# A change to a kernel

A Trainium2 kernel in raw Bass. Each change is traced through the code before it is run; then its result is given, and at the end why.

## The kernel

This version passes the check below.

~~~python
import concourse.bass as bass
from concourse import mybir
from contextlib import ExitStack
fp32 = mybir.dt.float32
i32 = mybir.dt.int32
ALU = mybir.AluOpType
ACT = mybir.ActivationFunctionType
LN_EPS = 1e-5
PI = 3.14159265358979
PI_BELOW = 3.1415925
TWO_PI = (6.28125, 1.9350051879882812e-3, 3.0199159819388e-7)
ROUND = 12582912.0
def conditioned_residual_stack(
    nc: bass.Bass,
    xT: bass.AP,
    subject: bass.AP,
    category: bass.AP,
    language: bass.AP,
    delta_t: bass.AP,
    W0T: bass.AP,
    b0: bass.AP,
    amp_tok: bass.AP,
    freq_tok: bass.AP,
    W2: bass.AP,
    b2: bass.AP,
    W1: bass.AP,
    b1T: bass.AP,
    Wup: bass.AP,
    bup: bass.AP,
    gamma: bass.AP,
    beta: bass.AP,
    out: bass.AP,
):
    B, P, C, N = xT.shape
    S, D = b0.shape
    K = b2.shape[0]
    L, A = b1T.shape[1], b1T.shape[0]
    U = 4
    YB = 4
    LAST = B - 1
    ctx = ExitStack()
    with ctx:
        def sb(name, shape, dt=fp32):
            return ctx.enter_context(nc.sbuf_tensor(name, shape, dt))
        def pb(name, shape):
            return ctx.enter_context(nc.psum_tensor(name, shape, fp32))
        def sem(name):
            return ctx.enter_context(nc.semaphore(name))
        w0_sb = sb("w0_sb", [P, S * C * D])
        w1_sb = sb("w1_sb", [P, L * C * A])
        wup_sb = sb("wup_sb", [A, L * D])
        b0_sb = sb("b0_sb", [P, S * D])
        gamma_sb = sb("gamma_sb", [P, L * D])
        beta_sb = sb("beta_sb", [P, L * D])
        b1_sb = sb("b1_sb", [A, L])
        ids = sb("ids", [1, 3 * B], i32)
        ident = sb("ident", [P, P])
        signed_swap = sb("signed_swap", [N, N])
        cos1 = sb("cos1", [N, B])
        sin1 = sb("sin1", [N, B])
        x_in = [sb(f"x_in{i}", [P, C * N]) for i in range(2)]
        w2_in = [sb(f"w2_in{i}", [P, C * D]) for i in range(2)]
        b2_in = [sb(f"b2_in{i}", [P, D]) for i in range(2)]
        x1 = sb("x1", [N, D])
        diag = sb("diag", [N, N])
        mix = [sb(f"mix{i}", [N, N]) for i in range(2)]
        x2T = sb("x2T", [P, C * N])
        x3 = [sb(f"x3_{i}", [N, D]) for i in range(2)]
        x3beta = [sb(f"x3beta{i}", [N, D]) for i in range(2)]
        x3T = sb("x3T", [P, C * N])
        h = sb("h", [N, A])
        hT = [sb(f"hT{i}", [A, N]) for i in range(2)]
        yb = [sb(f"yb{i}", [N, D]) for i in range(YB)]
        stats = sb("stats", [N, 6])
        mean_var = sb("mean_var", [N, 2])
        var_eps = sb("var_eps", [N, 1])
        eps = sb("eps", [N, 1])
        minus_half = sb("minus_half", [N, 1])
        rstd = sb("rstd", [N, 1])
        dt_sb = x1[:, 0:B]
        ang = x1[:, B:2 * B]
        turns = x1[:, 2 * B:3 * B]
        angle_sin = x1[:, 3 * B:4 * B]
        angle_cos = x3[0][:, 0:B]
        power = x3[0][:, B:2 * B]
        sine = x3[0][:, 2 * B:3 * B]
        cosine = x3[0][:, 3 * B:4 * B]
        cols = stats[:, 0:2]
        ps_l0 = pb("ps_l0", [N, D])
        ps_mix = pb("ps_mix", [P, C * N])
        ps_l2 = pb("ps_l2", [N, D])
        ps_x3T = pb("ps_x3T", [P, C * N])
        ps_h = pb("ps_h", [N, A])
        ps_hT = pb("ps_hT", [A, N])
        ps_up = pb("ps_up", [N, D])
        ids_loaded = sem("ids_loaded")
        small_loaded = sem("small_loaded")
        w0_loaded = sem("w0_loaded")
        b0_loaded = sem("b0_loaded")
        l3_loaded = sem("l3_loaded")
        x_loaded = [sem(f"x_loaded{i}") for i in range(2)]
        w2_loaded = [sem(f"w2_loaded{i}") for i in range(2)]
        b2_loaded = [sem(f"b2_loaded{i}") for i in range(2)]
        yb_loaded = [sem(f"yb_loaded{i}") for i in range(YB)]
        out_stored = [sem(f"out_stored{i}") for i in range(YB)]
        zeroed = sem("zeroed")
        consts_made = sem("consts_made")
        w0_folded = sem("w0_folded")
        power_made = sem("power_made")
        chained = sem("chained")
        angles_reduced = sem("angles_reduced")
        trig_made = sem("trig_made")
        coef_made = sem("coef_made")
        l0_done = sem("l0_done")
        mix_done = sem("mix_done")
        l2_done = sem("l2_done")
        x3T_done = sem("x3T_done")
        h_done = sem("h_done")
        hT_done = sem("hT_done")
        up_done = sem("up_done")
        x1_made = sem("x1_made")
        diag_made = sem("diag_made")
        mix_made = sem("mix_made")
        x2T_made = sem("x2T_made")
        w2_folded = sem("w2_folded")
        x3_made = sem("x3_made")
        x3T_made = sem("x3T_made")
        h_made = sem("h_made")
        hT_made = sem("hT_made")
        x3bias_made = sem("x3bias_made")
        x3beta_made = sem("x3beta_made")
        y_made = sem("y_made")
        stats_made = sem("stats_made")
        mean_made = sem("mean_made")
        var_eps_made = sem("var_eps_made")
        rstd_made = sem("rstd_made")
        scaled_made = sem("scaled_made")
        out_made = sem("out_made")
        block = ctx.enter_context(nc.Block())
        def subject_of(eng, s):
            return eng.value_load(ids[0:1, bass.ds(s, 1)], min_val=0, max_val=S - 1)
        def category_of(eng, s):
            return eng.value_load(ids[0:1, bass.ds(B + s, 1)], min_val=0, max_val=K - 1)
        def language_of(eng, s):
            return eng.value_load(ids[0:1, bass.ds(2 * B + s, 1)], min_val=0, max_val=L - 1)
        def diagonal_of(tile):
            return bass.AP(tile[:, :].tensor, 0, [[C * D, P], [D + P, C], [1, P]])
        def over_samples(eng, step):
            for s in range(U):
                step(s, s, s)
            with nc.Fori(U, B - U, U, engines=[eng.engine]) as i:
                for j in range(U):
                    step(i + j, U, j)
            for j in range(U):
                step(B - U + j, B - U + j, j)
        @block.sync
        def _(sp):
            for n, row in enumerate((subject, category, language)):
                sp.dma_start(ids[0:1, n * B:(n + 1) * B], row).then_inc(ids_loaded, 16)
            sp.dma_start(dt_sb, delta_t.partition_broadcast(N)).then_inc(small_loaded, 16)
            sp.dma_start(cols[:, 0:1], amp_tok).then_inc(small_loaded, 16)
            sp.dma_start(cols[:, 1:2], freq_tok).then_inc(small_loaded, 16)
            sp.dma_start(x_in[0][:, :], xT[0].rearrange("p c n -> p (c n)")).then_inc(x_loaded[0], 16)
            sp.dma_start(b0_sb[:, :], b0.rearrange("s d -> (s d)").partition_broadcast(P)).then_inc(b0_loaded, 16)
            sp.dma_start(w0_sb[:, :], W0T.rearrange("p s c d -> p (s c d)")).then_inc(w0_loaded, 16)
            sp.wait_ge(ids_loaded, 48)
            def step(s, k, j):
                cat = category_of(sp, s)
                if k >= 2:
                    sp.wait_ge(l2_done, s - 1)
                sp.dma_start(w2_in[j % 2][:, :], W2[bass.ds(cat, 1)].rearrange("o p c d -> p (o c d)"))\
                    .then_inc(w2_loaded[j % 2], 16)
                if k >= 2:
                    sp.wait_ge(x3_made, s - 1)
                sp.dma_start(b2_in[j % 2][:, :], b2[bass.ds(cat, 1)].rearrange("o d -> (o d)").partition_broadcast(P))\
                    .then_inc(b2_loaded[j % 2], 16)
                if k == 0:
                    for dst, src in ((w1_sb, W1.rearrange("p l c a -> p (l c a)")),
                                     (wup_sb, Wup.rearrange("p l d -> p (l d)")),
                                     (b1_sb, b1T),
                                     (gamma_sb, gamma.rearrange("l d -> (l d)").partition_broadcast(P)),
                                     (beta_sb, beta.rearrange("l d -> (l d)").partition_broadcast(P))):
                        sp.dma_start(dst[:, :], src).then_inc(l3_loaded, 16)
                if k >= YB:
                    sp.wait_ge(out_made, s - YB + 1)
                    sp.dma_start(out[bass.ds(s - YB, 1)].rearrange("o n d -> n (o d)"), yb[j % YB][:, :])\
                        .then_inc(out_stored[j % YB], 16)
                if k < LAST:
                    if k >= 1:
                        sp.wait_ge(l0_done, s)
                    sp.dma_start(x_in[(j + 1) % 2][:, :], xT[bass.ds(s + 1, 1)].rearrange("o p c n -> p (o c n)"))\
                        .then_inc(x_loaded[(j + 1) % 2], 16)
                lang = language_of(sp, s)
                if k >= YB:
                    sp.wait_ge(out_stored[j % YB], (s - j) * (16 // YB))
                sp.dma_start(yb[j % YB][:, :], bup[bass.ds(lang, 1)].rearrange("o d -> (o d)").partition_broadcast(P))\
                    .then_inc(yb_loaded[j % YB], 16)
            over_samples(sp, step)
            for s in range(B - YB, B):
                sp.wait_ge(out_made, s + 1)
                sp.dma_start(out[s], yb[s % YB][:, :]).then_inc(out_stored[s % YB], 16)
            for b in range(YB):
                sp.wait_ge(out_stored[b], 16 * (B // YB))
        @block.gpsimd
        def _(pool):
            pool.memset(ident[:, :], 0.0).then_inc(zeroed, 1)
            pool.memset(signed_swap[:, :], 0.0).then_inc(zeroed, 1)
            pool.memset(minus_half[:, :], -0.5).then_inc(zeroed, 1)
            pool.memset(eps[:, :], LN_EPS).then_inc(zeroed, 1)
            pool.wait_ge(zeroed, 4)
            pool.affine_select(out=ident[:, :], in_=ident[:, :], compare_op=ALU.not_equal, fill=1.0,
                               base=0, pattern=[[-1, P]], channel_multiplier=1).then_inc(consts_made, 1)
            pairs = signed_swap[:, :].rearrange("p (f e) -> p e f", e=2)
            pool.affine_select(out=pairs[:, 1], in_=pairs[:, 1], compare_op=ALU.not_equal, fill=1.0,
                               base=0, pattern=[[-2, N // 2]], channel_multiplier=1).then_inc(consts_made, 1)
            pool.affine_select(out=pairs[:, 0], in_=pairs[:, 0], compare_op=ALU.not_equal, fill=-1.0,
                               base=-1, pattern=[[-2, N // 2]], channel_multiplier=1).then_inc(consts_made, 1)
            pool.wait_ge(small_loaded, 48)
            pool.tensor_tensor(power, cols[:, 0:1].broadcast_to([N, B]), dt_sb, ALU.pow).then_inc(power_made, 1)
            pool.wait_ge(consts_made, 3)
            w0_v = w0_sb[:, :].rearrange("p (s c d) -> p s c d", s=S, c=C)
            for c in range(C):
                blk = w0_v[:, :, c, c * P:(c + 1) * P]
                if c == 0:
                    pool.wait_ge(w0_loaded, 16)
                pool.tensor_tensor(blk, blk, ident[:, :].unsqueeze(1).broadcast_to([P, S, P]), ALU.add)\
                    .then_inc(w0_folded, 1)
            pool.wait_ge(l3_loaded, 80)
            def fold(s, k, j):
                diagonal = diagonal_of(w2_in[j % 2])
                pool.wait_ge(w2_loaded[j % 2], (s - j) * 8 + 16 * (j // 2) + 16)
                pool.tensor_tensor(diagonal, diagonal, ident[:, :].unsqueeze(1).broadcast_to([P, C, P]), ALU.add)\
                    .then_inc(w2_folded, 1)
            def inverse_deviation(s):
                pool.wait_ge(mean_made, s + 1)
                pool.tensor_tensor(var_eps[:, :], mean_var[:, 1:2], eps[:, :], ALU.add).then_inc(var_eps_made, 1)
                pool.wait_ge(var_eps_made, s + 1)
                pool.tensor_tensor(rstd[:, :], var_eps[:, :], minus_half[:, :], ALU.pow).then_inc(rstd_made, 1)
            fold(0, 0, 0)
            def step(s, k, j):
                if k < LAST:
                    fold(s + 1, k + 1, j + 1)
                lang = language_of(pool, s)
                pool.wait_ge(yb_loaded[j % YB], (s - j) * (16 // YB) + 16)
                pool.wait_ge(x3_made, s + 1)
                pool.tensor_tensor(yb[j % YB][:, :], x3[j % 2][:, :], yb[j % YB][:, :], ALU.add)\
                    .then_inc(x3bias_made, 1)
                if k >= 2:
                    pool.wait_ge(out_made, s - 1)
                pool.tensor_tensor(x3beta[j % 2][:, :], x3[j % 2][:, :], beta_sb[:, bass.ds(lang * D, D)], ALU.add)\
                    .then_inc(x3beta_made, 1)
                if k >= 1:
                    inverse_deviation(s - 1)
            over_samples(pool, step)
            inverse_deviation(LAST)
        @block.scalar
        def _(act):
            act.wait_ge(angles_reduced, 1)
            act.activation(sine, angle_sin, ACT.Sin).then_inc(trig_made, 1)
            act.wait_ge(angles_reduced, 2)
            act.activation(cosine, angle_cos, ACT.Sin).then_inc(trig_made, 1)
            act.wait_ge(coef_made, 2)
            act.wait_ge(consts_made, 3)
            act.wait_ge(l3_loaded, 80)
            def make_diag(s, k):
                if k >= 1:
                    act.wait_ge(mix_made, s)
                act.activation(diag[:, :], ident[:, :], ACT.Copy, scale=cos1[:, bass.ds(s, 1)])\
                    .then_inc(diag_made, 1)
            def evacuate_mix(s, k):
                act.wait_ge(mix_done, s + 1)
                if k >= 1:
                    act.wait_ge(l2_done, s)
                act.activation(x2T[:, :], ps_mix[:, :], ACT.Copy).then_inc(x2T_made, 1)
            make_diag(0, 0)
            evacuate_mix(0, 0)
            def step(s, k, j):
                if k < LAST:
                    make_diag(s + 1, k + 1)
                act.wait_ge(x3T_done, s + 1)
                if k >= 1:
                    act.wait_ge(h_done, s)
                act.activation(x3T[:, :], ps_x3T[:, :], ACT.Copy).then_inc(x3T_made, 1)
                if k < LAST:
                    evacuate_mix(s + 1, k + 1)
                lang = language_of(act, s)
                act.wait_ge(hT_done, s + 1)
                if k >= 2:
                    act.wait_ge(up_done, s - 1)
                act.activation(hT[j % 2][:, :], ps_hT[:, :], ACT.Relu, bias=b1_sb[:, bass.ds(lang, 1)])\
                    .then_inc(hT_made, 1)
            over_samples(act, step)
        @block.vector
        def _(dve):
            chain = [0]
            def link(ins):
                chain[0] += 1
                ins.then_inc(chained, 1)
                dve.wait_ge(chained, chain[0])
            dve.wait_ge(small_loaded, 48)
            link(dve.tensor_scalar(ang, dt_sb, cols[:, 1:2], None, ALU.mult))
            for red, shift in ((angle_sin, 0.0), (angle_cos, 0.25)):
                link(dve.tensor_scalar(turns, ang, 0.5 / PI, shift, ALU.mult, ALU.add))
                link(dve.tensor_scalar(turns, turns, ROUND, None, ALU.add))
                link(dve.tensor_scalar(turns, turns, ROUND, None, ALU.subtract))
                link(dve.scalar_tensor_tensor(out=red, in0=turns, scalar=-TWO_PI[0], in1=ang,
                                              op0=ALU.mult, op1=ALU.add))
                for part in TWO_PI[1:]:
                    link(dve.scalar_tensor_tensor(out=red, in0=turns, scalar=-part, in1=red,
                                                  op0=ALU.mult, op1=ALU.add))
                link(dve.tensor_scalar(red, red, shift * 2 * PI, None, ALU.add))
                dve.tensor_scalar(red, red, PI_BELOW, -PI_BELOW, ALU.min, ALU.max).then_inc(angles_reduced, 1)
            dve.wait_ge(power_made, 1)
            dve.wait_ge(trig_made, 2)
            dve.tensor_tensor(sin1[:, :], power, sine, ALU.mult).then_inc(coef_made, 1)
            link(dve.tensor_tensor(cosine, power, cosine, ALU.mult))
            dve.tensor_scalar(cos1[:, :], cosine, 1.0, None, ALU.add).then_inc(coef_made, 1)
            dve.wait_ge(coef_made, 2)
            dve.wait_ge(consts_made, 3)
            dve.wait_ge(b0_loaded, 16)
            dve.wait_ge(l3_loaded, 80)
            def make_mix(s, k, j):
                dve.wait_ge(diag_made, s + 1)
                if k >= 2:
                    dve.wait_ge(mix_done, s - 1)
                dve.scalar_tensor_tensor(out=mix[j % 2][:, :], in0=signed_swap[:, :], scalar=sin1[:, bass.ds(s, 1)],
                                         in1=diag[:, :], op0=ALU.mult, op1=ALU.add).then_inc(mix_made, 1)
            def finish_l0(s, k):
                sub = subject_of(dve, s)
                dve.wait_ge(l0_done, s + 1)
                if k >= 1:
                    dve.wait_ge(mix_done, s)
                dve.tensor_tensor(x1[:, :], ps_l0[:, :], b0_sb[:, bass.ds(sub * D, D)], ALU.add).then_inc(x1_made, 1)
            def finish_l2(s, k, j):
                dve.wait_ge(b2_loaded[j % 2], (s - j) * 8 + 16 * (j // 2) + 16)
                dve.wait_ge(l2_done, s + 1)
                if k >= 2:
                    dve.wait_ge(x3T_done, s - 1)
                    dve.wait_ge(x3beta_made, s - 1)
                dve.tensor_tensor(x3[j % 2][:, :], ps_l2[:, :], b2_in[j % 2][:, :], ALU.add).then_inc(x3_made, 1)
            def finish_h(s, k):
                dve.wait_ge(h_done, s + 1)
                if k >= 1:
                    dve.wait_ge(hT_done, s)
                dve.tensor_copy(h[:, :], ps_h[:, :]).then_inc(h_made, 1)
            def normalise(s, j):
                lang = language_of(dve, s)
                y = yb[j % YB]
                dve.wait_ge(up_done, s + 1)
                dve.wait_ge(x3bias_made, s + 1)
                dve.tensor_tensor(y[:, :], ps_up[:, :], y[:, :], ALU.add).then_inc(y_made, 1)
                dve.wait_ge(y_made, s + 1)
                dve.bn_stats(stats[:, :], y[:, :]).then_inc(stats_made, 1)
                dve.wait_ge(coef_made, 2)
                dve.wait_ge(stats_made, s + 1)
                dve.bn_aggr(mean_var[:, :], stats[:, :]).then_inc(mean_made, 1)
                dve.wait_ge(mean_made, s + 1)
                dve.scalar_tensor_tensor(out=y[:, :], in0=y[:, :], scalar=mean_var[:, 0:1],
                                         in1=gamma_sb[:, bass.ds(lang * D, D)],
                                         op0=ALU.subtract, op1=ALU.mult).then_inc(scaled_made, 1)
                dve.wait_ge(rstd_made, s + 1)
                dve.wait_ge(scaled_made, s + 1)
                dve.wait_ge(x3beta_made, s + 1)
                dve.scalar_tensor_tensor(out=y[:, :], in0=y[:, :], scalar=rstd[:, 0:1], in1=x3beta[j % 2][:, :],
                                         op0=ALU.mult, op1=ALU.add).then_inc(out_made, 1)
            make_mix(0, 0, 0)
            finish_l0(0, 0)
            def step(s, k, j):
                finish_l2(s, k, j)
                if k < LAST:
                    make_mix(s + 1, k + 1, j + 1)
                    finish_l0(s + 1, k + 1)
                finish_h(s, k)
                if k >= 1:
                    normalise(s - 1, j - 1)
            over_samples(dve, step)
            normalise(LAST, LAST)
        @block.tensor
        def _(pe):
            def l0(s, k, j, sub, chunks):
                if chunks[0] == 0:
                    pe.wait_ge(x_loaded[j % 2], (s - j) * 8 + 16 * (j // 2) + 16)
                    if k >= 1:
                        pe.wait_ge(x1_made, s)
                for c in chunks:
                    mm = pe.matmul(ps_l0[:, :], x_in[j % 2][:, c * N:(c + 1) * N],
                                   w0_sb[:, bass.ds(sub * (C * D) + c * D, D)], start=(c == 0), stop=(c == C - 1))
                if chunks[-1] == C - 1:
                    mm.then_inc(l0_done, 1)
            def rotate(s, k, j):
                pe.wait_ge(x1_made, s + 1)
                pe.wait_ge(mix_made, s + 1)
                if k >= 1:
                    pe.wait_ge(x2T_made, s)
                for c in range(C):
                    mm = pe.matmul(ps_mix[:, c * N:(c + 1) * N], x1[:, c * P:(c + 1) * P], mix[j % 2][:, :],
                                   start=True, stop=True)
                mm.then_inc(mix_done, 1)
            def l2(s, k, j):
                pe.wait_ge(x2T_made, s + 1)
                pe.wait_ge(w2_folded, s + 1)
                if k >= 1:
                    pe.wait_ge(x3_made, s)
                for c in range(C):
                    mm = pe.matmul(ps_l2[:, :], x2T[:, c * N:(c + 1) * N], w2_in[j % 2][:, c * D:(c + 1) * D],
                                   start=(c == 0), stop=(c == C - 1))
                mm.then_inc(l2_done, 1)
            def transpose_x3(s, k, j):
                pe.wait_ge(x3_made, s + 1)
                if k >= 1:
                    pe.wait_ge(x3T_made, s)
                for c in range(C):
                    mm = pe.transpose(ps_x3T[:, c * N:(c + 1) * N], x3[j % 2][:, c * P:(c + 1) * P], ident[:, :])
                mm.then_inc(x3T_done, 1)
            def down(s, k, lang):
                pe.wait_ge(x3T_made, s + 1)
                if k >= 1:
                    pe.wait_ge(h_made, s)
                for c in range(C):
                    mm = pe.matmul(ps_h[:, :], x3T[:, c * N:(c + 1) * N],
                                   w1_sb[:, bass.ds(lang * (C * A) + c * A, A)], start=(c == 0), stop=(c == C - 1))
                mm.then_inc(h_done, 1)
            def transpose_h(s, k):
                pe.wait_ge(h_made, s + 1)
                if k >= 1:
                    pe.wait_ge(hT_made, s)
                pe.transpose(ps_hT[:, :], h[:, :], ident[:, :]).then_inc(hT_done, 1)
            def up(s, k, j, lang):
                pe.wait_ge(hT_made, s + 1)
                if k >= 1:
                    pe.wait_ge(y_made, s)
                pe.matmul(ps_up[:, :], hT[j % 2][:, :], wup_sb[:, bass.ds(lang * D, D)], start=True, stop=True)\
                    .then_inc(up_done, 1)
            pe.wait_ge(ids_loaded, 48)
            pe.wait_ge(w0_folded, C)
            pe.wait_ge(consts_made, 3)
            l0(0, 0, 0, subject_of(pe, 0), range(C))
            rotate(0, 0, 0)
            l2(0, 0, 0)
            pe.wait_ge(l3_loaded, 80)
            def step(s, k, j):
                if k < LAST:
                    sub = subject_of(pe, s + 1)
                    l0(s + 1, k + 1, j + 1, sub, range(0, C // 2))
                transpose_x3(s, k, j)
                if k < LAST:
                    l0(s + 1, k + 1, j + 1, sub, range(C // 2, C))
                lang = language_of(pe, s)
                down(s, k, lang)
                if k < LAST:
                    rotate(s + 1, k + 1, j + 1)
                transpose_h(s, k)
                if k >= 1:
                    up(s - 1, k - 1, j - 1, language_of(pe, s - 1))
                if k < LAST:
                    l2(s + 1, k + 1, j + 1)
            over_samples(pe, step)
            up(LAST, LAST, LAST, language_of(pe, LAST))
def kernel(**inputs):
    import numpy as _np
    import concourse.bacc as _bacc
    from concourse import mybir as _mybir
    from concourse.bass_utils import run_bass_kernel_spmd as _run
    a = {name: _np.asarray(v) for name, v in inputs.items()}
    x = a["x"]
    B, N, D = x.shape
    P = 128
    C = D // P
    def feature_major(w):
        n, _, cols = w.shape
        return w.reshape(n, C, P, cols).transpose(0, 2, 1, 3)
    arrays = {
        "xT": feature_major(x.transpose(0, 2, 1)),
        "subject": a["itok_B_0_7"].reshape(1, B),
        "category": a["itok_B_0_63"].reshape(1, B),
        "language": a["itok_B_0_8"].reshape(1, B),
        "delta_t": a["condB_deltat"].reshape(1, B),
        "W0T": feature_major(a["L0_cond_weight"].transpose(0, 2, 1)).transpose(1, 0, 2, 3),
        "b0": a["L0_cond_bias"],
        "amp_tok": _np.repeat(a["L1_cond_amplitudes"], 2).reshape(N, 1),
        "freq_tok": _np.repeat(a["L1_cond_frequencies"], 2).reshape(N, 1),
        "W2": feature_major(a["L2_cond_W"]),
        "b2": a["L2_cond_b"],
        "W1": feature_major(a["L3_cond_W1"]).transpose(1, 0, 2, 3),
        "b1T": a["L3_cond_b1"].transpose(1, 0),
        "Wup": a["L3_cond_W2"].transpose(1, 0, 2),
        "bup": a["L3_cond_b2"],
        "gamma": a["L3_cond_gamma"],
        "beta": a["L3_cond_beta"],
    }
    nc = _bacc.Bacc("TRN2", target_bir_lowering=False, num_devices=1,
                     dynamic_dma_scratch_size=1024)
    args = []
    for name in arrays:
        arrays[name] = _np.ascontiguousarray(arrays[name])
        args.append(nc.dram_tensor(name, arrays[name].shape, _mybir.dt.from_np(arrays[name].dtype),
                                   kind="ExternalInput").ap())
    args.append(nc.dram_tensor("out", (B, N, D), fp32, kind="ExternalOutput").ap())
    conditioned_residual_stack(nc, *args)
    r = _run(nc, [arrays], core_ids=[0])
    return r.results[0]["out"]
~~~

## The check

Each version is built for the chip and then run in the instruction-level simulator with its race detector on. The run must end, and the outputs must be finite and agree with the reference within bounds. A version can fail by a data race, a semaphore race, a deadlock, NaN or inf, wrong values, a read of memory that it has not written, or a refusal by the build. The simulator fills memory that was never written with NaN and refuses most reads of bytes that still belong to an earlier tile.

## Change 1, to the kernel above

~~~diff
--- before.py
+++ after.py
@@ -2,6 +2,7 @@
 from concourse import mybir
 from contextlib import ExitStack
 fp32 = mybir.dt.float32
+fp32r = mybir.dt.float32r
 i32 = mybir.dt.int32
 ALU = mybir.AluOpType
 ACT = mybir.ActivationFunctionType
@@ -36,7 +37,7 @@
     K = b2.shape[0]
     L, A = b1T.shape[1], b1T.shape[0]
     U = 4
-    YB = 4
+    YB = 2
     LAST = B - 1
     ctx = ExitStack()
     with ctx:
@@ -53,23 +54,25 @@
         gamma_sb = sb("gamma_sb", [P, L * D])
         beta_sb = sb("beta_sb", [P, L * D])
         b1_sb = sb("b1_sb", [A, L])
-        ids = sb("ids", [1, 3 * B], i32)
+        ids = sb("ids", [3, B], i32)
         ident = sb("ident", [P, P])
         signed_swap = sb("signed_swap", [N, N])
         cos1 = sb("cos1", [N, B])
         sin1 = sb("sin1", [N, B])
         x_in = [sb(f"x_in{i}", [P, C * N]) for i in range(2)]
         w2_in = [sb(f"w2_in{i}", [P, C * D]) for i in range(2)]
-        b2_in = [sb(f"b2_in{i}", [P, D]) for i in range(2)]
+        b2_in = sb("b2_in", [P, D])
         x1 = sb("x1", [N, D])
         diag = sb("diag", [N, N])
-        mix = [sb(f"mix{i}", [N, N]) for i in range(2)]
-        x2T = sb("x2T", [P, C * N])
+        mix = sb("mix", [N, N])
+        w2_hi = sb("w2_hi", [P, C * D], fp32r)
+        w2_lo = sb("w2_lo", [P, C * D], fp32r)
+        x2T_hi = sb("x2T_hi", [P, C * N], fp32r)
+        x2T_lo = sb("x2T_lo", [P, C * N], fp32r)
         x3 = [sb(f"x3_{i}", [N, D]) for i in range(2)]
-        x3beta = [sb(f"x3beta{i}", [N, D]) for i in range(2)]
         x3T = sb("x3T", [P, C * N])
         h = sb("h", [N, A])
-        hT = [sb(f"hT{i}", [A, N]) for i in range(2)]
+        hT = sb("hT", [A, N])
         yb = [sb(f"yb{i}", [N, D]) for i in range(YB)]
         stats = sb("stats", [N, 6])
         mean_var = sb("mean_var", [N, 2])
@@ -100,7 +103,7 @@
         l3_loaded = sem("l3_loaded")
         x_loaded = [sem(f"x_loaded{i}") for i in range(2)]
         w2_loaded = [sem(f"w2_loaded{i}") for i in range(2)]
-        b2_loaded = [sem(f"b2_loaded{i}") for i in range(2)]
+        b2_loaded = sem("b2_loaded")
         yb_loaded = [sem(f"yb_loaded{i}") for i in range(YB)]
         out_stored = [sem(f"out_stored{i}") for i in range(YB)]
         zeroed = sem("zeroed")
@@ -121,7 +124,10 @@
         x1_made = sem("x1_made")
         diag_made = sem("diag_made")
         mix_made = sem("mix_made")
-        x2T_made = sem("x2T_made")
+        x2T_hi_made = sem("x2T_hi_made")
+        x2T_lo_made = sem("x2T_lo_made")
+        w2_hi_made = sem("w2_hi_made")
+        w2_lo_made = sem("w2_lo_made")
         w2_folded = sem("w2_folded")
         x3_made = sem("x3_made")
         x3T_made = sem("x3T_made")
@@ -140,15 +146,16 @@
         def subject_of(eng, s):
             return eng.value_load(ids[0:1, bass.ds(s, 1)], min_val=0, max_val=S - 1)
         def category_of(eng, s):
-            return eng.value_load(ids[0:1, bass.ds(B + s, 1)], min_val=0, max_val=K - 1)
+            return eng.value_load(ids[1:2, bass.ds(s, 1)], min_val=0, max_val=K - 1)
         def language_of(eng, s):
-            return eng.value_load(ids[0:1, bass.ds(2 * B + s, 1)], min_val=0, max_val=L - 1)
+            return eng.value_load(ids[2:3, bass.ds(s, 1)], min_val=0, max_val=L - 1)
         def diagonal_of(tile):
             return bass.AP(tile[:, :].tensor, 0, [[C * D, P], [D + P, C], [1, P]])
+        halves = (slice(0, C * D // 2), slice(C * D // 2, C * D))
         def over_samples(eng, step):
             for s in range(U):
                 step(s, s, s)
-            with nc.Fori(U, B - U, U, engines=[eng.engine]) as i:
+            with nc.Fori(U, B - 2 * U + 1, U, engines=[eng.engine]) as i:
                 for j in range(U):
                     step(i + j, U, j)
             for j in range(U):
@@ -156,49 +163,66 @@
         @block.sync
         def _(sp):
             for n, row in enumerate((subject, category, language)):
-                sp.dma_start(ids[0:1, n * B:(n + 1) * B], row).then_inc(ids_loaded, 16)
+                sp.dma_start(ids[n:n + 1, :], row).then_inc(ids_loaded, 16)
             sp.dma_start(dt_sb, delta_t.partition_broadcast(N)).then_inc(small_loaded, 16)
             sp.dma_start(cols[:, 0:1], amp_tok).then_inc(small_loaded, 16)
             sp.dma_start(cols[:, 1:2], freq_tok).then_inc(small_loaded, 16)
-            sp.dma_start(x_in[0][:, :], xT[0].rearrange("p c n -> p (c n)")).then_inc(x_loaded[0], 16)
             sp.dma_start(b0_sb[:, :], b0.rearrange("s d -> (s d)").partition_broadcast(P)).then_inc(b0_loaded, 16)
             sp.dma_start(w0_sb[:, :], W0T.rearrange("p s c d -> p (s c d)")).then_inc(w0_loaded, 16)
             sp.wait_ge(ids_loaded, 48)
-            def step(s, k, j):
+            def load_w2(s, k, j):
                 cat = category_of(sp, s)
                 if k >= 2:
-                    sp.wait_ge(l2_done, s - 1)
+                    sp.wait_ge(w2_lo_made, 2 * s - 2)
                 sp.dma_start(w2_in[j % 2][:, :], W2[bass.ds(cat, 1)].rearrange("o p c d -> p (o c d)"))\
                     .then_inc(w2_loaded[j % 2], 16)
+            def load_x(s, k, j):
                 if k >= 2:
-                    sp.wait_ge(x3_made, s - 1)
-                sp.dma_start(b2_in[j % 2][:, :], b2[bass.ds(cat, 1)].rearrange("o d -> (o d)").partition_broadcast(P))\
-                    .then_inc(b2_loaded[j % 2], 16)
-                if k == 0:
-                    for dst, src in ((w1_sb, W1.rearrange("p l c a -> p (l c a)")),
-                                     (wup_sb, Wup.rearrange("p l d -> p (l d)")),
-                                     (b1_sb, b1T),
-                                     (gamma_sb, gamma.rearrange("l d -> (l d)").partition_broadcast(P)),
-                                     (beta_sb, beta.rearrange("l d -> (l d)").partition_broadcast(P))):
-                        sp.dma_start(dst[:, :], src).then_inc(l3_loaded, 16)
-                if k >= YB:
-                    sp.wait_ge(out_made, s - YB + 1)
-                    sp.dma_start(out[bass.ds(s - YB, 1)].rearrange("o n d -> n (o d)"), yb[j % YB][:, :])\
-                        .then_inc(out_stored[j % YB], 16)
-                if k < LAST:
-                    if k >= 1:
-                        sp.wait_ge(l0_done, s)
-                    sp.dma_start(x_in[(j + 1) % 2][:, :], xT[bass.ds(s + 1, 1)].rearrange("o p c n -> p (o c n)"))\
-                        .then_inc(x_loaded[(j + 1) % 2], 16)
+                    sp.wait_ge(l0_done, s - 1)
+                sp.dma_start(x_in[j % 2][:, :], xT[bass.ds(s, 1)].rearrange("o p c n -> p (o c n)"))\
+                    .then_inc(x_loaded[j % 2], 16)
+            def load_b2(s, k):
+                cat = category_of(sp, s)
+                if k >= 1:
+                    sp.wait_ge(x3_made, s)
+                sp.dma_start(b2_in[:, :], b2[bass.ds(cat, 1)].rearrange("o d -> (o d)").partition_broadcast(P))\
+                    .then_inc(b2_loaded, 16)
+            def store_out(s, j):
+                sp.wait_ge(out_made, s + 1)
+                sp.dma_start(out[bass.ds(s, 1)].rearrange("o n d -> n (o d)"), yb[j % YB][:, :])\
+                    .then_inc(out_stored[j % YB], 16)
+            def load_bup(s, k, j):
                 lang = language_of(sp, s)
                 if k >= YB:
-                    sp.wait_ge(out_stored[j % YB], (s - j) * (16 // YB))
+                    sp.wait_ge(out_stored[j % YB], (s - j) * (16 // YB) + 16 * (j // YB))
                 sp.dma_start(yb[j % YB][:, :], bup[bass.ds(lang, 1)].rearrange("o d -> (o d)").partition_broadcast(P))\
                     .then_inc(yb_loaded[j % YB], 16)
+            load_x(0, 0, 0)
+            load_w2(0, 0, 0)
+            load_w2(1, 1, 1)
+            load_b2(0, 0)
+            for dst, src in ((w1_sb, W1.rearrange("p l c a -> p (l c a)")),
+                             (wup_sb, Wup.rearrange("p l d -> p (l d)")),
+                             (b1_sb, b1T),
+                             (gamma_sb, gamma.rearrange("l d -> (l d)").partition_broadcast(P)),
+                             (beta_sb, beta.rearrange("l d -> (l d)").partition_broadcast(P))):
+                sp.dma_start(dst[:, :], src).then_inc(l3_loaded, 16)
+            load_bup(0, 0, 0)
+            load_x(1, 1, 1)
+            def step(s, k, j):
+                if k < LAST:
+                    load_b2(s + 1, k + 1)
+                if k < LAST - 1:
+                    load_w2(s + 2, k + 2, j + 2)
+                if k >= YB - 1:
+                    store_out(s - YB + 1, j + 1)
+                if k < LAST - 1:
+                    load_x(s + 2, k + 2, j + 2)
+                if k < LAST:
+                    load_bup(s + 1, k + 1, j + 1)
             over_samples(sp, step)
-            for s in range(B - YB, B):
-                sp.wait_ge(out_made, s + 1)
-                sp.dma_start(out[s], yb[s % YB][:, :]).then_inc(out_stored[s % YB], 16)
+            for s in range(B - YB + 1, B):
+                store_out(s, s)
             for b in range(YB):
                 sp.wait_ge(out_stored[b], 16 * (B // YB))
         @block.gpsimd
@@ -237,18 +261,19 @@
                 pool.wait_ge(var_eps_made, s + 1)
                 pool.tensor_tensor(rstd[:, :], var_eps[:, :], minus_half[:, :], ALU.pow).then_inc(rstd_made, 1)
             fold(0, 0, 0)
+            fold(1, 1, 1)
             def step(s, k, j):
-                if k < LAST:
-                    fold(s + 1, k + 1, j + 1)
                 lang = language_of(pool, s)
                 pool.wait_ge(yb_loaded[j % YB], (s - j) * (16 // YB) + 16)
                 pool.wait_ge(x3_made, s + 1)
                 pool.tensor_tensor(yb[j % YB][:, :], x3[j % 2][:, :], yb[j % YB][:, :], ALU.add)\
                     .then_inc(x3bias_made, 1)
-                if k >= 2:
-                    pool.wait_ge(out_made, s - 1)
-                pool.tensor_tensor(x3beta[j % 2][:, :], x3[j % 2][:, :], beta_sb[:, bass.ds(lang * D, D)], ALU.add)\
+                pool.wait_ge(x3T_done, s + 1)
+                pool.wait_ge(x3bias_made, s + 1)
+                pool.tensor_tensor(x3[j % 2][:, :], x3[j % 2][:, :], beta_sb[:, bass.ds(lang * D, D)], ALU.add)\
                     .then_inc(x3beta_made, 1)
+                if k < LAST - 1:
+                    fold(s + 2, k + 2, j + 2)
                 if k >= 1:
                     inverse_deviation(s - 1)
             over_samples(pool, step)
@@ -271,11 +296,19 @@
                 act.wait_ge(mix_done, s + 1)
                 if k >= 1:
                     act.wait_ge(l2_done, s)
-                act.activation(x2T[:, :], ps_mix[:, :], ACT.Copy).then_inc(x2T_made, 1)
+                act.activation(x2T_hi[:, :], ps_mix[:, :], ACT.Copy).then_inc(x2T_hi_made, 1)
+            def round_w2(s, k, j):
+                act.wait_ge(w2_folded, s + 1)
+                if k >= 1:
+                    act.wait_ge(l2_done, s)
+                for half in halves:
+                    act.activation(w2_hi[:, half], w2_in[j % 2][:, half], ACT.Copy).then_inc(w2_hi_made, 1)
             make_diag(0, 0)
+            round_w2(0, 0, 0)
             evacuate_mix(0, 0)
             def step(s, k, j):
                 if k < LAST:
+                    round_w2(s + 1, k + 1, j + 1)
                     make_diag(s + 1, k + 1)
                 act.wait_ge(x3T_done, s + 1)
                 if k >= 1:
@@ -285,9 +318,9 @@
                     evacuate_mix(s + 1, k + 1)
                 lang = language_of(act, s)
                 act.wait_ge(hT_done, s + 1)
-                if k >= 2:
-                    act.wait_ge(up_done, s - 1)
-                act.activation(hT[j % 2][:, :], ps_hT[:, :], ACT.Relu, bias=b1_sb[:, bass.ds(lang, 1)])\
+                if k >= 1:
+                    act.wait_ge(up_done, s)
+                act.activation(hT[:, :], ps_hT[:, :], ACT.Relu, bias=b1_sb[:, bass.ds(lang, 1)])\
                     .then_inc(hT_made, 1)
             over_samples(act, step)
         @block.vector
@@ -321,9 +354,9 @@
             dve.wait_ge(l3_loaded, 80)
             def make_mix(s, k, j):
                 dve.wait_ge(diag_made, s + 1)
-                if k >= 2:
-                    dve.wait_ge(mix_done, s - 1)
-                dve.scalar_tensor_tensor(out=mix[j % 2][:, :], in0=signed_swap[:, :], scalar=sin1[:, bass.ds(s, 1)],
+                if k >= 1:
+                    dve.wait_ge(mix_done, s)
+                dve.scalar_tensor_tensor(out=mix[:, :], in0=signed_swap[:, :], scalar=sin1[:, bass.ds(s, 1)],
                                          in1=diag[:, :], op0=ALU.mult, op1=ALU.add).then_inc(mix_made, 1)
             def finish_l0(s, k):
                 sub = subject_of(dve, s)
@@ -331,13 +364,25 @@
                 if k >= 1:
                     dve.wait_ge(mix_done, s)
                 dve.tensor_tensor(x1[:, :], ps_l0[:, :], b0_sb[:, bass.ds(sub * D, D)], ALU.add).then_inc(x1_made, 1)
+            def rest_of_w2(s, k, j):
+                if k >= 1:
+                    dve.wait_ge(l2_done, s)
+                for n, half in enumerate(halves):
+                    dve.wait_ge(w2_hi_made, 2 * s + n + 1)
+                    dve.tensor_tensor(w2_lo[:, half], w2_in[j % 2][:, half], w2_hi[:, half].bitcast(fp32),
+                                      ALU.subtract).then_inc(w2_lo_made, 1)
+            def rest_of_x2T(s, k):
+                dve.wait_ge(x2T_hi_made, s + 1)
+                if k >= 1:
+                    dve.wait_ge(l2_done, s)
+                dve.tensor_tensor(x2T_lo[:, :], ps_mix[:, :], x2T_hi[:, :].bitcast(fp32), ALU.subtract)\
+                    .then_inc(x2T_lo_made, 1)
             def finish_l2(s, k, j):
-                dve.wait_ge(b2_loaded[j % 2], (s - j) * 8 + 16 * (j // 2) + 16)
+                dve.wait_ge(b2_loaded, s * 16 + 16)
                 dve.wait_ge(l2_done, s + 1)
                 if k >= 2:
-                    dve.wait_ge(x3T_done, s - 1)
-                    dve.wait_ge(x3beta_made, s - 1)
-                dve.tensor_tensor(x3[j % 2][:, :], ps_l2[:, :], b2_in[j % 2][:, :], ALU.add).then_inc(x3_made, 1)
+                    dve.wait_ge(out_made, s - 1)
+                dve.tensor_tensor(x3[j % 2][:, :], ps_l2[:, :], b2_in[:, :], ALU.add).then_inc(x3_made, 1)
             def finish_h(s, k):
                 dve.wait_ge(h_done, s + 1)
                 if k >= 1:
@@ -361,16 +406,21 @@
                 dve.wait_ge(rstd_made, s + 1)
                 dve.wait_ge(scaled_made, s + 1)
                 dve.wait_ge(x3beta_made, s + 1)
-                dve.scalar_tensor_tensor(out=y[:, :], in0=y[:, :], scalar=rstd[:, 0:1], in1=x3beta[j % 2][:, :],
+                dve.scalar_tensor_tensor(out=y[:, :], in0=y[:, :], scalar=rstd[:, 0:1], in1=x3[j % 2][:, :],
                                          op0=ALU.mult, op1=ALU.add).then_inc(out_made, 1)
             make_mix(0, 0, 0)
+            rest_of_w2(0, 0, 0)
             finish_l0(0, 0)
+            rest_of_x2T(0, 0)
             def step(s, k, j):
                 finish_l2(s, k, j)
                 if k < LAST:
+                    rest_of_w2(s + 1, k + 1, j + 1)
                     make_mix(s + 1, k + 1, j + 1)
                     finish_l0(s + 1, k + 1)
                 finish_h(s, k)
+                if k < LAST:
+                    rest_of_x2T(s + 1, k + 1)
                 if k >= 1:
                     normalise(s - 1, j - 1)
             over_samples(dve, step)
@@ -391,19 +441,25 @@
                 pe.wait_ge(x1_made, s + 1)
                 pe.wait_ge(mix_made, s + 1)
                 if k >= 1:
-                    pe.wait_ge(x2T_made, s)
+                    pe.wait_ge(x2T_lo_made, s)
                 for c in range(C):
-                    mm = pe.matmul(ps_mix[:, c * N:(c + 1) * N], x1[:, c * P:(c + 1) * P], mix[j % 2][:, :],
+                    mm = pe.matmul(ps_mix[:, c * N:(c + 1) * N], x1[:, c * P:(c + 1) * P], mix[:, :],
                                    start=True, stop=True)
                 mm.then_inc(mix_done, 1)
-            def l2(s, k, j):
-                pe.wait_ge(x2T_made, s + 1)
-                pe.wait_ge(w2_folded, s + 1)
+            def l2(s, k):
+                pe.wait_ge(x2T_hi_made, s + 1)
                 if k >= 1:
                     pe.wait_ge(x3_made, s)
-                for c in range(C):
-                    mm = pe.matmul(ps_l2[:, :], x2T[:, c * N:(c + 1) * N], w2_in[j % 2][:, c * D:(c + 1) * D],
-                                   start=(c == 0), stop=(c == C - 1))
+                for n, (x, w) in enumerate(((x2T_hi, w2_hi), (x2T_hi, w2_lo), (x2T_lo, w2_hi))):
+                    if n == 0:
+                        pe.wait_ge(w2_hi_made, 2 * s + 2)
+                    if n == 1:
+                        pe.wait_ge(w2_lo_made, 2 * s + 2)
+                    if n == 2:
+                        pe.wait_ge(x2T_lo_made, s + 1)
+                    for c in range(C):
+                        mm = pe.matmul(ps_l2[:, :], x[:, c * N:(c + 1) * N], w[:, c * D:(c + 1) * D],
+                                       start=(n == 0 and c == 0), stop=(n == 2 and c == C - 1))
                 mm.then_inc(l2_done, 1)
             def transpose_x3(s, k, j):
                 pe.wait_ge(x3_made, s + 1)
@@ -429,14 +485,14 @@
                 pe.wait_ge(hT_made, s + 1)
                 if k >= 1:
                     pe.wait_ge(y_made, s)
-                pe.matmul(ps_up[:, :], hT[j % 2][:, :], wup_sb[:, bass.ds(lang * D, D)], start=True, stop=True)\
+                pe.matmul(ps_up[:, :], hT[:, :], wup_sb[:, bass.ds(lang * D, D)], start=True, stop=True)\
                     .then_inc(up_done, 1)
             pe.wait_ge(ids_loaded, 48)
             pe.wait_ge(w0_folded, C)
             pe.wait_ge(consts_made, 3)
             l0(0, 0, 0, subject_of(pe, 0), range(C))
             rotate(0, 0, 0)
-            l2(0, 0, 0)
+            l2(0, 0)
             pe.wait_ge(l3_loaded, 80)
             def step(s, k, j):
                 if k < LAST:
@@ -453,7 +509,7 @@
                 if k >= 1:
                     up(s - 1, k - 1, j - 1, language_of(pe, s - 1))
                 if k < LAST:
-                    l2(s + 1, k + 1, j + 1)
+                    l2(s + 1, k + 1)
             over_samples(pe, step)
             up(LAST, LAST, LAST, language_of(pe, LAST))
 def kernel(**inputs):
~~~

### Trace

1. Hunks in order.
- `fp32r` is added and `YB` goes 4→2, which touches `yb`, `yb_loaded` and `out_stored`.
- `ids` becomes `[3, B]`, one row per id list.
- `b2_in`, `mix` and `hT` become single buffers, and `x3beta` is dropped. `w2_hi/lo` and `x2T_hi/lo` are added as fp32r.
- `b2_loaded` becomes a single semaphore, and four hi/lo semaphores appear.
- The `Fori` bound changes to `B - 2 * U + 1`.
- The sync queue is split into helpers, and loads are issued one step earlier.
- Pool: `fold` runs two ahead, and beta is added in place into `x3`.
- Scalar: `round_w2` is added, and `hT` waits on `up_done` s.
- Vector: `rest_of_w2` and `rest_of_x2T` are added, with changed waits in `make_mix` and `finish_l2`.
- Tensor: three-term `l2`, and `rotate` waits on `x2T_lo_made`.

2. Loop bound. For B a multiple of 4, starts 4, 8, … below B-7 end at B-8. The old bound B-4 with step 4 also ended at B-8. The trips are identical, and the tail still starts at B-4.

3. Ids. Three DMAs write rows 0, 1 and 2, and the loaders read `ids[0:1]`, `ids[1:2]` and `ids[2:3]` at column s. Every row is written before `ids_loaded` reaches 48, and the row/list pairing agrees. Whether a register load may start at partition 1 or 2 is not stated by the Trainium skill, so a small doubt stays.

4. w2 ring. `load_w2(s+2)` waits `w2_lo_made` ≥ 2s+2, that is, both halves of sample s. Each half's subtraction waited for the matching `w2_hi_made`, so the Scalar reads of `w2_in` are also finished. For s=0 the value is 2, and `rest_of_w2(0)` gives exactly 2. `fold` for sample 2 (j'=2) waits 0+16+16=32 on slot 0, the second load. For sample 5 reached from j=3 (s'=5, j'=5) it waits 0+32+16=48 on slot 1, the third load (1, 3, 5). The counts agree.

5. hi/lo tensors. `w2_hi`, `w2_lo`, `x2T_hi` and `x2T_lo` are overwritten for s+1 only after `l2_done` ≥ s+1. The PE waited on both lo semaphores before that increment, so the Vector reads of the hi tensors are covered too. `ps_mix` is read by Scalar, then by Vector after `x2T_hi_made`, so those two do not collide in the bank. The next `rotate` waits `x2T_lo_made`. The subtraction has one PSUM input and one SBUF input, which is legal for VectorE. The matmul operands are both fp32r, and `start` is set only at n=0, c=0, so one group accumulates over 3C matmuls. The split drops only lo×lo.

6. Single buffers. `b2_in` for s+1 is loaded after `x3_made` ≥ s+1, and `finish_l2` waits 16s+16, so one load is in flight at a time. `make_mix(s)` waits `mix_done` ≥ s, the last reader of `mix`. `hT` for s waits `up_done` ≥ s. All three close.

7. `x3` in place. Pool waits `x3T_done` s+1 and `x3bias_made` s+1 before overwriting. Vector's `normalise` waits `x3beta_made`, and `finish_l2(s)` waits `out_made` s-1, so sample s-2 is through. Closed.

8. Is there a cycle in the reordered queues? Pool step s runs `fold(s+2)` before `inverse_deviation(s-1)`, on which `normalise(s-1)` depends. The sync queue issues `load_w2(s+2)` before `store_out(s-1)`, and its waits are `x3_made` s+1 and `w2_lo_made` 2s+2, both from Vector work ahead of `normalise(s-1)`. `load_x(s+1)` is in sync step s-1, behind `out_made` s-1, which Vector step s-1 supplies. `l2(s)` follows `up(s-2)`, whose `hT_made` s-1 comes from Scalar step s-2. No circular wait is found.

9. `yb` ring on the sync side. `load_bup` waits `(s - j) * (16 // YB) + 16 * (j // YB)`. For sample 2 that is 16 (store 0), for sample 3 it is 16 (store 1), and for sample 4 reached with j'=4 it is 0+32 (stores 0 and 2). `store_out(s-1, j+1)` picks the slot of parity s-1. The final waits of 16·B/2 match. This side gained the extra term.

10. `yb` ring on the Pool side. The unchanged line is `pool.wait_ge(yb_loaded[j % YB], (s - j) * (16 // YB) + 16)`. With YB=4, j//4 was always 0. With YB=2:
- s=0, slot 0: 16, correct.
- s=1, slot 1: 16, correct.
- s=2, j=2, slot 0: 0·8+16 = 16, but the load for sample 2 brings slot 0 to 32.
- s=3, slot 1: 16, but 32 is needed.
- s=4, j=0: 32+16=48, the third load, correct again.
- s=6, j=2: (6-2)·8+16=48, but 64 is needed.

So for j=2 and j=3 the wait was already met by the previous load.

11. Does another wait order sample 2's bup DMA before the Pool add? The DMA is issued in sync step 1, last, after `store_out(0)` and `out_stored[0]` ≥ 16. Pool at s=2 then waits `x3_made` ≥ 3. `finish_l2(2)` waits on `b2_loaded` 48, `l2_done` 3 and `out_made` 1. The b2 load of sample 2 was issued before the bup load in the same step. None of these takes `yb_loaded[0]` at 32. The only waits on `yb_loaded` are Pool's own, and the next one on slot 0 is at s=4. The DMA page says only the full completion count shows that data has landed, and queue position orders nothing. The DMA write of `yb[0]` and Pool's read and write of `yb[0]` therefore have no order between them.

12. Could it be a semaphore race instead? The value 16 on slot 0 is reached by load 0 alone, and load 2 is issued after Pool's first pass. The wait is stale rather than ambiguous, so the conflict is on the bytes of `yb`.

13. Space. `w2_hi`, `w2_lo` and the second x2T tensor are added; a b2 buffer, a mix, two x3beta, an hT and two yb tiles are removed. Dimensions are not printed, so the total cannot be formed and the residual chance of a refusal is small.

14. Weighing. The hi/lo split, the in-place beta and the queue order all close. The stale `yb_loaded` wait fails at sample 2, in the unrolled head, and the missing order is there on every schedule. A detector should report an unordered DMA write against the Pool access of `yb[0]` before any output comparison. Forecast: a data race.

Verdict before the run: it fails with a data race (chance of passing: 4 in 100).

### Result

The version failed with a data race.

~~~text
RaceCondition: Single-core race (core 0)
WRITE(yb0) without proper synchronization with prior op READ(yb0) that updates out_stored0 to 16, but this WRITE only waited on out_stored0 >= 0. The prior op is SDMA packets on HWDGE queue of SP (qSPDynamicHW) engines 0,1,2,3,4,5,6,7,8,9,10,11,12,13,14,15 (#25 on engine 0).
Prior Instruction I-201 :  SP DMACopy wait:S[out_made]>=1 out=[dt.float32@out_set:[[512, 128], [1, 512]]] in=[dt.float32@yb0_set:[[512, 128], [1, 512]]] queue=qSPDynamicHW mode=Copy oob_is_err=True cce_op=AluOpType.bypass single_packet=False ant_dge_precooked=True  update:S[out_stored0]+=16
Current Instruction I-862 :  PL TensorTensor wait:S[x3_made]>=3 out=[dt.float32@yb0_set:[[512, 128], [1, 512]]] in=[dt.float32@x3_0_set:[[512, 128], [1, 512]], dt.float32@yb0_set:[[512, 128], [1, 512]]] op=AluOpType.add  update:S[x3bias_made]++1
~~~

## Trying a fix

Steps 10 and 11 found this fault. I-862, with `x3_made` >= 3, is Pool's add for sample 2; I-201, with `out_made` >= 1, is store 0. Pool's stale 16 bypasses load 2, which waited for `out_stored0` 16. The unchanged wait needs the ring term missed when `YB` became 2.

~~~diff
--- before.py
+++ after.py
@@ -265,5 +265,5 @@
             def step(s, k, j):
                 lang = language_of(pool, s)
-                pool.wait_ge(yb_loaded[j % YB], (s - j) * (16 // YB) + 16)
+                pool.wait_ge(yb_loaded[j % YB], (s - j) * (16 // YB) + 16 * (j // YB) + 16)
                 pool.wait_ge(x3_made, s + 1)
                 pool.tensor_tensor(yb[j % YB][:, :], x3[j % 2][:, :], yb[j % YB][:, :], ALU.add)\
~~~

Samples 0 to 3 now wait for 16, 16, 32 and 32, and sample 6 for 64, so the add follows its own bias load and, through it, the earlier store. The longer wait adds no cycle: that store needs `out_made` s-1, whose `rstd` Pool supplies one step earlier. No space changes. The remaining risk is a hidden fault after sample 2, in the loop or in the fp32r accuracy; the other rings' counts recount correctly. Chance of passing: 92 in 100.

The patched version passed the check.

The pass confirms that the single added term clears the reported race and that no second fault lay behind it in the simulator; the patched version was not run on a chip. The patch cures the fault: Pool now waits for the load whose bytes it adds, and no more. It gives up no part of the change and only an overlap that was never safe. The code shows no other place to mend.

## Why change 1 failed

The n-th load into a ring slot is complete only at 16·n. `(s - j) * (16 // YB) + 16` yields that count only while j < YB, but j runs to 3. With `YB = 4` the term `j // YB` was always zero, which protected the line.

A chip is exposed too (not run): the DMA page says only the full completion count shows that data has landed. Pool could overwrite bytes still being stored, or add before the bias arrives and lose its sum to the load.

The trace in hindsight. The forecast was right. Step 10 decided it, and its counts recount correctly; step 11 rules out another ordering path for the load.

Step 14 is false in one detail: "should report an unordered DMA write against the Pool access". The reported prior access is the store's read of `yb0`, against Pool's write; the cause is the same wait. Step 11's "queue position orders nothing" is too wide: within one ring, a later packet's write comes after an earlier packet's read. That does not order Pool behind a DMA, so the verdict stands.

Step 1's "loads are issued one step earlier" is also inexact: that holds for the x, b2 and bup loads, but `load_w2(s + 2)` in step s replaces a load of sample s, which is two steps earlier. The verdict does not rest on it.

Step 3's doubt about register loads from partitions 1 and 2 is settled for the build and the simulator by the patched version, as is step 13's about space. No run settles step 3's doubt for the chip.

To carry over. When a ring's depth or the loop's unroll factor changes, recompute every wait threshold on its semaphores for each j, on the consumer's side as well as the loader's. A stale load wait also loses the order it carried behind the previous store of that slot.
